# A change to a kernel

A Trainium2 kernel in raw Bass. Each change is traced through the code before it is run; then its result is given, and at the end why.

## The inputs

From the reference program:

~~~python
kernel_name = 'mk_xattn_ffn_d1_seqx_r8_1b0d84'
~~~

The reference program's inputs, by name, type and shape:

~~~text
x: float32 [64, 64, 256]
ctx_2048: float32 [64, 64, 256]
mask_BxSx4224_bf0: bool [64, 64, 528]
L0_xattn_wq: float32 [256, 256]
L0_xattn_wk: float32 [256, 256]
L0_xattn_wv: float32 [256, 256]
L0_xattn_wo: float32 [256, 256]
L0_ffn_router_weight: float32 [32, 256]
L0_ffn_w_gate: float32 [32, 256, 96]
L0_ffn_w_up: float32 [32, 256, 96]
L0_ffn_w_down: float32 [32, 96, 256]
L0_ffn_sw_gate: float32 [256, 512]
L0_ffn_sw_up: float32 [256, 512]
L0_ffn_sw_down: float32 [512, 256]
L0_ffn_sgate_w: float32 [256, 1]
~~~

## The kernel

This version passes the check below. Parts that the changes do not touch are left out, as marked.

~~~python
from contextlib import ExitStack
import numpy as np
import concourse.bass as bass
from concourse import mybir
ALU = mybir.AluOpType
ACT = mybir.ActivationFunctionType
AXIS = mybir.AxisListType
F32 = mybir.dt.float32
F32R = mybir.dt.float32r
BF16 = mybir.dt.bfloat16
F16 = mybir.dt.float16
I32 = mybir.dt.int32
U32 = mybir.dt.uint32
P = 128
D = 256
DC = D // P
SEQ = 64
EXPERTS = 32
# ... lines 19 to 27 left out
def build_xattn_moe(nc, x, ctx_t, wq_t, wk_t, wv, wo_t, router_t, w_gate_up, w_down,
# ... lines 29 to 31 left out
    blocks = tiles // 2
# ... lines 33 to 38 left out
    GT = 4
# ... lines 40 to 57 left out
    with ExitStack() as stack:
        def sb(name, shape, dt=F32):
            return stack.enter_context(nc.sbuf_tensor(name, shape, dt))
# ... lines 61 to 69 left out
            return which[:, n * 2 * D:(n + 1) * 2 * D].rearrange("p (j d) -> p j d", j=2)
        resid = sb("resid", [P, tiles, D])
        (hnt_rounded,) = under(("hnt_rounded", DC * tokens, F32R))
        hnt = sb("hnt", [P, DC, tokens])
        hn_hi = sb("hn_hi", [P, DC, GT * P], F32R)
        (gu_rounded,) = under(("gu_rounded", DC * EXPERTS * 2 * F, F32R))
        w_gu = sb("w_gu", [P, DC, EXPERTS, 2 * F])
        dead_gu = w_gu[:, :, :, :].rearrange("p c e f -> p (c e f)")
        scaled = [dead_gu[:, 1024 + 1024 * n:2048 + 1024 * n].rearrange("p (t d) -> p t d", t=4) for n in range(2)]
        hn_hi_last = gu_rounded[:, 0:DC * GT * P].rearrange("p (c t) -> p c t", c=DC)
        (ws_rounded,) = under(("ws_rounded", DC * 2 * FS, F32R))
        ws_gu = sb("ws_gu", [P, DC, 2 * FS])
# ... lines 82 to 87 stand in the diff
        plain, split = under(("att_plain", 12 * 512, F32), ("att_split", 4 * 512, F32R))
        hn_lo_all = hnt_rounded[:, :].rearrange("p (c t) -> p c t", c=DC)
        ws_lo = ws_rounded[:, :].rearrange("p (c e) -> p c e", c=DC)
        hn_hi_drain = plain_r[:, 3 * 512:5 * 512].rearrange("p (c t) -> p c t", c=DC)
        arena = sb("arena", [P, 8192])
        w_dn = arena[0:F, 0:EXPERTS * D].rearrange("f (e d) -> f e d", e=EXPERTS)
        picked = [arena[:, 2048 * n:2048 * n + 2048].rearrange("p (t k d) -> p t k d", t=2, k=TOP)
                  for n in range(YR)]
        xn, xn_r = by_tile(plain, 0), by_tile(plain_r, 0)
        values = [plain[:, 512 * at:512 * at + 1024].rearrange("p (q d) -> p q d", q=4) for at in (1, 7)]
        ctxt_sb = [by_chunk(plain, 3 + n) for n in range(2)]
        qt, kt = by_chunk(plain, 5), by_chunk(plain, 6)
        keys_of = [plain[:, 0:12 * 512].rearrange("p (n c t) -> p n c t", n=12, c=DC)[:, 3 + u:7:3 - u, :, :]
                   for u in range(2)]
        probs = plain[:, 9 * 512:9 * 512 + 256].rearrange("p (j s k) -> p j s k", j=2, s=2)
        probs_r = plain_r[:, 9 * 512:9 * 512 + 256].rearrange("p (j q) -> p j q", j=2)
        probst = plain[:, 10 * 512:10 * 512 + 256].rearrange("p (j q) -> p j q", j=2)
        xnt_hi, xnt_lo, ctxt_hi, ctxt_lo = (by_chunk(split, n) for n in range(4))
        wd_hi = plain_r[:, 5 * 512:7 * 512].rearrange("p (f d) -> p f d", f=FB)
        wd_lo = [plain_r[:, at:at + D] for at in (11 * 512, 11 * 512 + 256, 9 * 512 + 256, 10 * 512 + 256)]
        act_hi = split[:, 0:FB * 512].rearrange("p (f t) -> p f t", f=FB)
# ... lines 109 to 114 stand in the diff
        arena2 = sb("arena2", [P, 4096])
        w_hi = [by_chunk(w_hi_all, n) for n in range(4)]
        w_lo = [by_chunk(w_lo_all, n) for n in range(4)]
        gt = [arena2[:, 512 * n:512 * n + 512].rearrange("p (s c q) -> p s c q", s=2, c=DC)
              for n in range(2)]
        gu_copy = [hnt[:, s, 0:4 * DC * 2 * F].rearrange("p (q c f) -> p q c f", q=4, c=DC) for s in range(2)]
        dn_copy = act_t[0:F, :, :].rearrange("f b w -> f (b w)").rearrange("f (s q d) -> f s q d", s=2, q=4)
        down_e = [arena2[:, 1024 + 512 * n:1536 + 512 * n].rearrange("p (s d) -> p s d", s=2)
                  for n in range(DOWNS)]
        act_e = [arena2[:, 3072 + 192 * n:3264 + 192 * n].rearrange("p (s f) -> p s f", s=2)
                 for n in range(2)]
        act_e_r = [w_lo_all[:, 1024 + 192 * n:1216 + 192 * n].rearrange("p (s f) -> p s f", s=2)
# ... lines 127 to 151 left out
        logits = sb("logits", [P, tiles, EXPERTS + 1])
# ... lines 153 to 161 left out
        before = sb("before", [P, P], F16)
# ... lines 163 to 178 left out
        slot_no = sb("slot_no", [P, slot_tiles])
        count_ci = sb("count_ci", [EXPERTS, 1], I32)
        padded_ci = sb("padded_ci", [EXPERTS, 2], I32)
        padded_c = sb("padded_c", [EXPERTS, 2])
        last_c = sb("last_c", [EXPERTS, 2])
        ends_c = sb("ends_c", [EXPERTS, 2])
        starts_c = sb("starts_c", [EXPERTS, 2])
        shift_c = sb("shift_c", [EXPERTS, 2])
        meant = sb("meant", [P, 4, TOP])
        meant_both = sb("meant_both", [P, 4, 2, TOP])
        back_to = sb("back_to", [P, 4, 4, 2])
        back = sb("back", [P, slot_tiles], I32)
# ... lines 191 to 198 stand in the diff
        total_view = b_k[0:EXPERTS, 4:5]
        from_view, new_view = b_p[:, 0:columns], b_p[:, columns:2 * columns]
        gt_banks = (b_t, b_p)
        gu_views = [bank[:, 0:4 * F].rearrange("p (s f) -> p s f", s=2) for bank in (b_q, b_o)]
        down_banks = (b_k, b_y)
        act_banks = (b_v, b_s)
        gate_banks, up_banks, sum_banks = (b_q, b_s), (b_v, b_k), (b_y, b_o)
        last_banks = (b_y, b_v, b_o, b_q)
        LAST_ORDER = ((0, 0), (0, 2), (1, 0), (1, 2), (0, 1), (0, 3), (1, 1), (1, 3),
                      *((f, t) for t in range(GT) for f in range(2, FB)))
        drain_gates, drain_ups, drain_sums = (b_k, b_t), (b_v, b_s), (b_o, b_q)
        S = {n: sem(n) for n in (
            "consts", "dve_consts", "no_rows", "shared_w", "expert_w", "down_w",
            "x_stats", "x_moments", "log_ready", "rstd_ready", "h_log_ready", "h_rstd_ready", "xn_ready", "xnt_psum", "xnt_ready", "xnt_lo_ready",
            "w_hi_ready", "w_lo_ready", "wvo_psum", "ctxt_hi_ready", "ctxt_lo_ready", "c_psum", "c_ready",
# ... lines 214 to 220 stand in the diff
            "count_psum", "ends_psum", "table_psum", "route_dve", "route_act", "tables_ready",
            "turned_psum", "gt_ready", "worked_psum", "gate_e_ready", "act_e_ready",
            "act_et_ready", "down_ready",
            "gu_copied", "rounded", "ws_hi_ready", "ws_lo_ready", "hn_hi_ready", "hn_lo_ready", "dn_copied_act", "dn_copied_dve",
            "meant_ready", "meant_both_ready", "back_to_ready", "back_ready",
            "wd_hi_ready", "wd_lo_ready", "act_hi_ready", "act_lo_ready",
            "sg_psum", "su_psum", "silu_ready", "shared_act", "shared_psum", "unit_psum", "shared_added", "sums_scaled",
            "pick_step", "first_gates", "fold_step", "out_done")}
        w_in = [sem(f"{w}_in") for w in ("wq", "wk", "wv", "wo", "router")]
        x_in = [sem(f"x_in{u}") for u in range(2)]
        ctxt_in = [sem(f"ctxt_in{u}") for u in range(2)]
        rows_sent = [sem(f"rows_sent{u}") for u in range(RING)]
# ... lines 233 to 235 left out
        AMID, BEHIND = groups, EARLY
        POOL_CONSTS = 16
        IDENT_MADE = 5
        WARMING = 16
        GATED = 2 * GT
        DVE_CONSTS = 2
        MARK = {"padded": 7, "ends": 11, "from": 30, "gate_den": 32}
        def wait(eng, name, count):
            if count > 0:
                eng.wait_ge(S[name], count)
        def drained(n):
# ... lines 247 to 252 stand in the diff
            return resid[:, t, :]
        def group_of(which, g):
            return which[:, :, GT * P * g:GT * P * g + GT * P]
        def hi_of(g):
            if g == 1:
                return hn_hi_drain
            if g == EARLY + 2:
                return logits_rounded[:, :].rearrange("p (c t) -> p c t", c=DC)
            if g == EARLY + 3:
                return hn_hi_last
            return group_of(hn_lo_all, EARLY - 1) if g == EARLY else hn_hi[:, :, :]
# ... lines 264 to 290 left out
        def load_weight(eng, n):
            w, src = list(zip((*w_att, wr[:, :, :]), (wq_t, wk_t, wv, wo_t, router_t)))[n]
            eng.dma_start(w, src.rearrange("(c p) e -> p c e", p=P)).then_inc(w_in[n], 16)
        block = stack.enter_context(nc.Block())
        @block.sync
        def _(sp):
# ... lines 297 to 347 left out
            def first_rows(pair):
                first = column_of(pair)
                _, values = nc.values_load_multi_w_load_instructions(
                    tile_row[0:1, first:first + sum(8 if mixed(p) else 2 for p in range(pair, pair + 4))],
                    engines=[mybir.EngineType.SP], min_val=0, max_val=EXPERTS * tokens - QUARTER,
                    skip_runtime_bounds_check_because="a tile's first row is a row of an expert's "
                                                      "region, at most its count less a tile on")
# ... lines 355 to 359 left out
            for pair in range(pairs):
# ... lines 361 to 363 left out
                at = rows_at[column_of(pair) - column_of(pair - pair % 4):]
                wait(sp, "turned_psum", pair - RING + 1)
                wait(sp, "back_ready", (pair - RING) // 2 + 1)
                for n in range(2 * P // size):
                    s, q = divmod(n, P // size)
                    sp.dma_start(loaded[size * q:size * q + size, u, s, :].bitcast(F32), sent[bass.ds(at[n], size), :]) \
# ... lines 370 to 457 left out
        def _(act):
# ... lines 459 to 462 left out
            act.copy(ident_r[:, :], ident[:, :]).then_inc(S["rounded"], 1)
            act.copy(xn_r.rearrange("p j (c q) -> p (j c) q", c=DC),
                     ident[:, :].unsqueeze(1).broadcast_to([P, 2 * DC, P])).then_inc(S["rounded"], 1)
            act.copy(probs_r, ident[:, :].unsqueeze(1).broadcast_to([P, 2, P])).then_inc(S["rounded"], 1)
            def weight_hi(n):
                act.wait_ge(w_in[n], 16)
                act.copy(w_hi[n], w_att[n]).then_inc(S["w_hi_ready"], 1)
            def product_hi():
                act.wait_ge(S["wvo_psum"], 1)
                act.copy(w_hi[2].rearrange("p c e -> p (c e)"), b_o[:, :]).then_inc(S["w_hi_ready"], 1)
# ... lines 473 to 489 left out
            def split_act_hi(g, f):
# ... lines 491 to 493 left out
                act.copy(act_hi[:, f, :], act_t[:, f, :]).then_inc(S["act_hi_ready"], 1)
            def split_ws_hi(n):
# ... lines 496 to 498 left out
                act.copy(ws_hi[:, n // 2, piece], ws_gu[:, n // 2, piece]).then_inc(S["ws_hi_ready"], 1)
            def split_hn_hi(g):
                wait(act, "hnt_ready", 2 * g + 2)
# ... lines 502 to 507 left out
                act.copy(hi_of(g), group_of(hnt, g)).then_inc(S["hn_hi_ready"], 1)
# ... lines 509 to 519 left out
            def h_roots(b):
                inverse_roots(1, b, "h_moments_s", "hn_ready", "h_log_ready", "h_rstd_ready")
# ... lines 522 to 525 left out
            def number(b):
                wait(act, "hn_ready", b + 1)
                act.copy(rows[:, b % RING, :, D + 2 * TOP:ROW], place_no[:, 2 * b:2 * b + 2, :]) \
                    .then_inc(S["numbered"], 1)
            def name(b):
                wait(act, "top_idx_ready", b + 1)
                act.activation(rows[:, b % RING, :, D:D + TOP], top_idx[b % 2][:, :, 0:TOP].bitcast(I32),
                               ACT.Identity, bias=one[:, :]).then_inc(S["named_ready"], 1)
            def top_exps(b):
                wait(act, "top_diff_ready", b + 1)
                act.activation(top_exp[:, b % 2, :, :], top_exp[:, b % 2, :, :], ACT.Exp) \
                    .then_inc(S["top_exp_ready"], 1)
            for n in range(-1, blocks + 4):
                if there(n - 1):
                    b = n - 1
                    wait(act, "v_psum", b + 1)
                    for h in range(2):
# ... lines 543 to 553 stand in the diff
                    wait(act, "negmax_ready", b + 1)
                    for j in range(2):
                        last = act.activation(probs[:, j, :, :], scores[:, j, :, :], ACT.Exp,
                                              bias=negmax[:, j:j + 1], accum_out=rowsum[b % 2][:, j:j + 1])
                    last.then_inc(S["probs_ready"], 1)
                if there(n - 3):
                    number(n - 3)
                if n == blocks + 1:
                    act.preload_act_table_set("natural_log_exp_and_others")
                if there(n - 2):
                    h_roots(n - 2)
                if there(n - 3):
                    name(n - 3)
                if there(n - 1):
                    b = n - 1
                    wait(act, "c_psum", b + 1)
                    for h in range(2):
                        last = act.copy(values[b % 2][0:SEQ, h::2, :],
                                        b_y[SEQ * h:SEQ * h + SEQ, :].rearrange("p (j d) -> p j d", j=2))
                    last.then_inc(S["c_ready"], 1)
                if there(n):
                    wait(act, "q_psum", n + 1)
                    act.activation(qt.rearrange("p c t -> p (c t)"), b_q[:, :], ACT.Copy, scale=SCALE) \
                        .then_inc(S["qt_ready"], 1)
                if there(n):
                    wait(act, "k_psum", n + 1)
                    act.copy(kt.rearrange("p c t -> p (c t)"), b_k[:, :]).then_inc(S["kt_ready"], 1)
# ... lines 581 to 586 stand in the diff
                    wait(act, "probst_psum", n)
                    act.copy(probst.rearrange("p j q -> p (j q)"), b_p[:, 0:256]) \
                        .then_inc(S["probst_ready"], 1)
                if there(n):
                    act.wait_ge(ctxt_in[n % 2], 16 * (n // 2 + 1))
                    wait(act, "c_psum", n)
                    act.copy(ctxt_hi, ctxt_sb[n % 2]).then_inc(S["ctxt_hi_ready"], 1)
# ... lines 594 to 599 stand in the diff
                    if n - blocks == 2:
                        wait(act, "shared_psum", 1)
                    if n == blocks:
                        wait(act, "scores_psum", blocks)
                        act.copy(wd_hi, ws_d[:, :, :]).then_inc(S["wd_hi_ready"], 1)
                    for part in drained(n):
                        drain_silu(part)
                if there(n + 1):
                    wait(act, "v_psum", n + 1)
                    wait(act, "xnt_psum", n + 2)
                    act.copy(xnt_hi.rearrange("p c t -> p (c t)"), b_t[:, :]).then_inc(S["xnt_ready"], 1)
                    if n == -1:
                        weight_hi(1)
                        product_hi()
# ... lines 614 to 619 stand in the diff
                    split_hn_hi(0)
                if n == blocks:
                    split_hn_hi(1)
                if 0 <= n - blocks < FB - 1 and (n - blocks) // 2 in SPLIT_GROUPS:
                    for part in drained(n):
                        split_act_hi(part // FB, part % FB)
            for f in (2, 3):
                split_act_hi(1, f)
            wait(act, "logits_ready", blocks)
            act.activation(gate_den[:, GATED:tiles], logits[:, GATED:tiles, EXPERTS], ACT.Exp, scale=-1.0) \
                .then_inc(S["route_act"], 1)
            split_hn_hi(2)
            copied_e = {}
            def experts_to_copy(pair):
                first = column_of(pair)
                _, values = nc.values_load_multi_w_load_instructions(
                    tile_expert[0:1, first:first + 8], engines=[mybir.EngineType.Activation],
                    min_val=0, max_val=EXPERTS - 1,
                    skip_runtime_bounds_check_because="a tile's first row over the rows of a region "
                                                      "is the number of an expert")
                copied_e[pair] = values
            def copy_gate_up(pair, first, end):
# ... lines 642 to 645 left out
                for q in range(first, end):
                    last = act.copy(gu_copy[q // 4][:, q % 4, :, :],
# ... lines 648 to 666 left out
            def expert_gt(pair):
                wait(act, "worked_psum", pair - 1)
                wait(act, "turned_psum", pair + 1)
                act.copy(gt[pair % 2].rearrange("p s c q -> p (s c q)"), gt_banks[pair % 2][:, :]) \
# ... lines 671 to 676 left out
            def copy_down(pair, first):
# ... lines 678 to 681 left out
                for q in (first, first + 1):
                    last = act.copy(dn_copy[:, 1, q, :], w_dn[:, bass.ds(copied_e[pair][4 + q], 1), :]
                                    .rearrange("f e d -> f (e d)"))
                if first == 2:
# ... lines 686 to 725 left out
        def _(pe):
# ... lines 727 to 742 left out
            def shared_products(g, f, bank, first_column, done):
                at = first_column + P * f
                first = f == 0 and first_column == 0
                if first and g == 0:
                    pe.wait_ge(S["ws_lo_ready"], 2 * DC)
                if first:
                    wait(pe, "hn_hi_ready", g + 1)
                last = three_products(bank[:, :], False,
                                      lambda part, c: (ws_hi, ws_lo)[part][:, c, at:at + P],
                                      lambda part, c: (hi_of(g), group_of(hn_lo_all, g))[part][:, c, :],
                                      "hn_lo_ready" if first else None, g + 1)
# ... lines 754 to 812 left out
                    pe.wait_ge(S["w_lo_ready"], n + 1)
                wait(pe, "xnt_ready", b + 1)
                for m in range(DC):
                    last = three_products(bank[:, 256 * m:256 * m + 256], False,
                                          lambda part, c: w[part][:, c, P * m:P * m + P],
                                          lambda part, c: (xnt_hi, xnt_lo)[part][:, c, :],
                                          "xnt_lo_ready", b + 1)
                last.then_inc(S[name], 1)
            def turn_rows(n):
                b = n - 2
                wait(pe, "hn_ready", b + 1)
                wait(pe, "qt_ready", min(n + 1, blocks))
# ... lines 825 to 830 stand in the diff
                        last = pe.transpose(hnt_bank(n)[:, at:at + P].bitcast(F32R),
                                            loaded[:, b % RING, j, P * c:P * c + P], ident_r[:, :])
                last.then_inc(S["hnt_psum"], 1)
            for n in range(-1, blocks + 4):
                if there(n - 1):
                    b = n - 1
                    wait(pe, "ctxt_hi_ready", b + 1)
                    wait(pe, "c_ready", b)
                    if b == 0:
                        pe.wait_ge(S["w_lo_ready"], 4)
                    for j in range(2):
                        last = three_products(
                            b_y[:, 256 * j:256 * j + 256], True,
                            lambda part, c: (ctxt_hi, ctxt_lo)[part][:, c, P * j:P * j + P],
                            lambda part, c: (w_hi[3], w_lo[3])[part][:, c, :],
                            "ctxt_lo_ready", b + 1)
# ... lines 847 to 852 stand in the diff
                        pe.wait_ge(S["shared_w"], 16 * (DC + 1))
                    if n == blocks + 2:
                        wait(pe, "attended", blocks)
                        split_down(0, drain_sums)
                    for part in drained(n):
                        wait(pe, "silu_ready", part - 1)
                        shared_products(part // FB, part % FB, drain_gates[part % 2], 0, "sg_psum")
                if there(n):
                    wait(pe, "kt_ready", n)
                    projection(n, 1, b_k, "k_psum")
                    if there(n - 2):
                        turn_rows(n)
                if there(n - 1):
                    wait(pe, "probs_ready", n)
                    wait(pe, "pos_read", n - 3)
                    wait(pe, "logits_ready", n - 2)
                    for j in range(2):
                        last = pe.transpose(b_p[:, P * j:P * j + P].bitcast(F32R), probs_r[:, j, :],
# ... lines 871 to 890 left out
                if there(n + 1):
                    b = n + 1
                    if b == 0:
                        pe.wait_ge(w_in[2], 16)
                        pe.wait_ge(w_in[3], 16)
# ... lines 896 to 899 left out
                    for c in range(DC):
                        for j in range(2):
                            at = 256 * c + P * j
                            last = pe.transpose(b_t[:, at:at + P].bitcast(F32R),
# ... lines 904 to 907 left out
                if there(n):
# ... lines 909 to 913 left out
                    for j in range(2):
                        for c in range(DC):
                            for h in range(2):
                                at = P * j + SEQ * h
                                last = pe.matmul(scores[SEQ * h:SEQ * h + SEQ, j, :, :],
                                                 qt[:, c, at:at + SEQ], keys_of[u][:, :, c, at:at + SEQ],
# ... lines 920 to 922 left out
                if there(n - 1):
                    b = n - 1
                    u = b % 2
                    wait(pe, "attended", b)
                    if b == 0:
                        pe.wait_ge(S["w_lo_ready"], 3)
                    wait(pe, "probst_ready", b + 1)
                    wait(pe, "v_ready", b + 1)
                    wait(pe, "c_ready", b + 1)
                    for j in range(2):
                        for h in range(2):
                            part = slice(SEQ * h, SEQ * h + SEQ)
                            last = pe.matmul(b_o[part, 256 * j:256 * j + 256], probst[:, j, part],
                                             values[u][:, 2 * j + h, :], start=True, stop=True,
                                             tile_position=(0, SEQ * h))
# ... lines 938 to 953 stand in the diff
                    u = b % 2
                    wait(pe, "chosen_ready", b + 1)
                    wait(pe, "taken_ready", 2 * b + 1)
                    wait(pe, "pos_read", b)
                    pe.matmul(pos_bank, before[:, :], chosen[u][:, :, :].rearrange("p j e -> p (j e)"),
                              start=True, stop=False)
                    pe.matmul(pos_bank, ones_h[:, :], taken[u][:, :, :].rearrange("p j e -> p (j e)"),
                              start=False, stop=True).then_inc(S["pos_psum"], 1)
            def region_ends():
                pe.wait_ge(S["route_dve"], MARK["padded"])
                wait(pe, "silu_ready", 2 * FB)
                pe.matmul(ends_view, upto[:, :], padded_c[:, :], start=True, stop=True)
# ... lines 966 to 973 left out
            def expert_transpose(pair, signalled=False):
# ... lines 975 to 977 left out
                for s in range(2):
                    for c in range(DC):
                        at = 256 * s + P * c
                        last = pe.transpose(gt_banks[pair % 2][:, at:at + P].bitcast(F32R),
# ... lines 982 to 1005 left out
            def experts_of(pair):
                if mixed(pair):
                    return None
                first = column_of(pair)
                _, values = nc.values_load_multi_w_load_instructions(
                    tile_expert[0:1, first:first + 2], engines=[mybir.EngineType.PE],
                    min_val=0, max_val=EXPERTS - 1,
                    skip_runtime_bounds_check_because="a tile's first row over the rows of a region "
# ... lines 1014 to 1116 left out
        def _(dve):
# ... lines 1118 to 1128 left out
            def weight_lo(n):
                dve.wait_ge(S["w_hi_ready"], n + 1)
                dve.tensor_tensor(w_lo[n], w_att[n], w_hi[n].bitcast(F32), ALU.subtract) \
                    .then_inc(S["w_lo_ready"], 1)
            def product_lo():
                dve.wait_ge(S["w_hi_ready"], 3)
                dve.tensor_tensor(w_lo[2].rearrange("p c e -> p (c e)"), b_o[:, :],
                                  w_hi[2].bitcast(F32).rearrange("p c e -> p (c e)"), ALU.subtract) \
                    .then_inc(S["w_lo_ready"], 1)
            def normalize(b, mo, first, dst, done):
                for j in range(2):
                    last = dve.tensor_scalar(dst[:, j, 0:D], tile_of(2 * b + j), mo[:, j, 0:1],
                                             rstd[:, first + j:first + j + 1], ALU.subtract, ALU.mult)
                last.then_inc(S[done], 1)
            def split_ws_lo(n):
                wait(dve, "ws_hi_ready", n + 1)
                piece = slice(FS * (n % 2), FS * (n % 2) + FS)
                dve.tensor_tensor(ws_lo[:, n // 2, piece], ws_gu[:, n // 2, piece],
                                  ws_hi[:, n // 2, piece].bitcast(F32), ALU.subtract).then_inc(S["ws_lo_ready"], 1)
            def split_hn_lo(g):
                wait(dve, "hn_hi_ready", g + 1)
                wait(dve, "logits_psum", 2 * g + 2)
                dve.tensor_tensor(group_of(hn_lo_all, g), group_of(hnt, g), hi_of(g).bitcast(F32), ALU.subtract) \
                    .then_inc(S["hn_lo_ready"], 1)
            def split_act_lo(g, f):
                wait(dve, "act_hi_ready", split_until(g, f))
                dve.tensor_tensor(act_lo[:, f, :], act_t[:, f, :], act_hi[:, f, :].bitcast(F32), ALU.subtract) \
                    .then_inc(S["act_lo_ready"], 1)
            def split_wd_lo():
                dve.wait_ge(S["wd_hi_ready"], 1)
                for f in range(FB):
                    last = dve.tensor_tensor(wd_lo[f], ws_d[:, f, :], wd_hi[:, f, :].bitcast(F32), ALU.subtract)
# ... lines 1161 to 1166 left out
            def drain_mul(part):
                wait(dve, "silu_ready", part + 1)
                wait(dve, "su_psum", part + 1)
                place = act_t[:, part % FB, :]
                dve.tensor_tensor(place, drain_ups[part % 2][:, :], place, ALU.mult) \
                    .then_inc(S["shared_act"], 1)
            def drain_add(g):
                wait(dve, "shared_psum", g + 1)
                wait(dve, "first_gates", 3)
                for t in range(GT):
                    tile = tile_of(GT * g + t)
                    dve.scalar_tensor_tensor(
                        tile, drain_sums[t // 2][:, 256 * (t % 2):256 * (t % 2) + 256],
                        shared_gate[:, GT * g + t:GT * g + t + 1], tile, ALU.mult, ALU.add) \
                        .then_inc(S["shared_added"], 1)
            def scaled_add(g):
                wait(dve, "sums_scaled", g - BEHIND + 1)
                four = resid[:, GT * g:GT * g + GT, :]
                dve.tensor_tensor(four, four, scaled[g % 2], ALU.add).then_inc(S["shared_added"], GT)
            def shared_add(g):
                wait(dve, "shared_psum", sums_until(g) + 1)
                for t in range(GT):
# ... lines 1189 to 1193 left out
                    dve.scalar_tensor_tensor(
                        tile, view,
                        shared_gate[:, GT * g + t:GT * g + t + 1], tile, ALU.mult, ALU.add) \
                        .then_inc(S["shared_added"], 1)
            def weights_sum(b):
                wait(dve, "top_exp_ready", b + 1)
                wait(dve, "weights_ready", b)
                dve.tensor_reduce(top_sum[:, b % 2, :], top_exp[:, b % 2, :, :], AXIS.X,
                                  ALU.add).then_inc(S["top_sum_ready"], 1)
# ... lines 1203 to 1211 left out
            for n in range(-2, blocks + 5):
                if there(n - 1):
                    wait(dve, "ctxt_hi_ready", n)
                    dve.tensor_tensor(ctxt_lo, ctxt_sb[(n - 1) % 2], ctxt_hi.bitcast(F32), ALU.subtract) \
                        .then_inc(S["ctxt_lo_ready"], 1)
                if there(n):
                    wait(dve, "xnt_ready", n + 1)
                    dve.tensor_tensor(xnt_lo.rearrange("p c t -> p (c t)"), b_t[:, :],
                                      xnt_hi.bitcast(F32).rearrange("p c t -> p (c t)"), ALU.subtract) \
# ... lines 1221 to 1225 left out
                if there(n - 1):
# ... lines 1227 to 1229 left out
                    dve.tensor_reduce(negmax[:, :], scores, AXIS.XY, ALU.max, negate=True) \
                        .then_inc(S["negmax_ready"], 1)
                if there(n - 2):
# ... lines 1233 to 1235 left out
                    for j in range(2):
                        tile = tile_of(2 * b + j)
                        last = dve.scalar_tensor_tensor(tile, b_o[:, 256 * j:256 * j + 256],
                                                        rinv[b % 4][:, j:j + 1], tile, ALU.mult, ALU.add)
                    last.then_inc(S["attended"], 1)
                if there(n - 2):
                    wait(dve, "attended", n - 1)
                    row_stats(n - 2, h_stats, "h_stats_s")
                if n == blocks + 1:
                    wait(dve, "first_gates", 1)
                    dve.tensor_scalar(gate_den[:, 0:GATED], gate_den[:, 0:GATED], 1.0, None, ALU.add) \
# ... lines 1247 to 1252 stand in the diff
                    b = n - 4
                    whole = [P, 2, TOP, EXPERTS]
                    wait(dve, "slot_ready", b)
                    wait(dve, "logits_ready", min(b + 2, blocks))
                    wait(dve, "pos_psum", b + 1)
                    dve.tensor_tensor(slot_prod[:, :, :, :], onehot[:, :, :, :],
                                      pos_view.unsqueeze(2).broadcast_to(whole), ALU.mult) \
                        .then_inc(S["pos_read"], 1)
                if there(n - 2):
                    wait(dve, "hn_ready", n - 2)
                    row_moments(n - 2, h_stats, "h_stats_s", h_moments, "h_moments_s")
                if there(n - 4):
                    weights_inverse(n - 4)
                if there(n - 3):
                    b = n - 3
                    wait(dve, "logits_ready", b + 1)
                    for j in range(2):
                        last = dve.max(top_val[b % 2][:, j, :], logits[:, 2 * b + j, 0:EXPERTS])
# ... lines 1271 to 1273 left out
                    for j in range(2):
                        last = dve.max_index(top_idx[b % 2][:, j, :], top_val[b % 2][:, j, :],
                                             logits[:, 2 * b + j, 0:EXPERTS])
                    last.then_inc(S["top_idx_ready"], 1)
                    wait(dve, "weights_ready", b - 1)
                    dve.tensor_tensor(top_exp[:, b % 2, :, :], top_val[b % 2][:, :, 0:TOP],
                                      top_val[b % 2][:, :, 0:1].broadcast_to([P, 2, TOP]), ALU.subtract) \
                        .then_inc(S["top_diff_ready"], 1)
                if there(n - 4):
                    b = n - 4
                    wait(dve, "pos_read", b + 1)
                    with nc.allow_low_precision(reason="one whole number and zeros"):
                        dve.tensor_reduce(slot[:, 2 * b:2 * b + 2, :], slot_prod[:, :, :, :], AXIS.X,
                                          ALU.add).then_inc(S["slot_ready"], 1)
                if there(n - 4):
                    weights(n - 4)
                if there(n - 2):
# ... lines 1291 to 1297 left out
                    normalize(b, h_moments, 2, rows[:, u, :, :], "hn_ready")
# ... lines 1299 to 1322 left out
                if there(n - 3):
                    b = n - 3
                    wait(dve, "onehot_ready", b + 1)
                    with nc.allow_low_precision(reason="sums of 0 and 1, exact in float16"):
                        dve.tensor_reduce(chosen[b % 2][:, :, :],
                                          onehot[:, :, :, :].rearrange("p t k e -> p t e k"),
                                          AXIS.X, ALU.add).then_inc(S["chosen_ready"], 1)
                if there(n - 1):
                    wait(dve, "probs_ready", n)
                    wait(dve, "attended", n - 4)
                    dve.reciprocal(rinv[(n - 1) % 4][:, :], rowsum[(n - 1) % 2][:, :]) \
                        .then_inc(S["rinv_ready"], 1)
                if there(n - 3):
                    b = n - 3
                    wait(dve, "chosen_ready", b + 1)
                    wait(dve, "taken_ready", 2 * b)
                    dve.tensor_tensor(taken[b % 2][:, 1, :], taken[b % 2][:, 0, :],
                                      chosen[b % 2][:, 0, :], ALU.add).then_inc(S["taken_ready"], 1)
# ... lines 1341 to 1346 stand in the diff
                    split_hn_lo(0)
                if n == blocks:
                    split_wd_lo()
                if n == blocks + 1:
                    split_act_lo(0, 0)
                    split_act_lo(0, 1)
                    split_hn_lo(1)
                if n == blocks + 2:
                    drain_add(0)
                if n == blocks + 3:
                    split_act_lo(1, 0)
                    split_act_lo(1, 1)
# ... lines 1359 to 1374 left out
            n = made_by(dve.tensor_scalar(count_ci[:, :], count_view, region[:, :], float(QUARTER - 1),
                                          ALU.subtract, ALU.add))
# ... lines 1377 to 1382 left out
            made_by(dve.tensor_scalar(last_c[:, 0:1], count_view, float(P), region[:, :], ALU.subtract,
                                      ALU.max))
            made_by(dve.tensor_scalar(last_c[:, 1:2], count_view, float(QUARTER), region[:, :],
                                      ALU.subtract, ALU.max))
            made_by(dve.tensor_copy(padded_c[:, 0:1], padded_ci[:, 0:1]))
            made_by(dve.tensor_tensor(padded_c[:, 1:2], padded_ci[:, 1:2], padded_ci[:, 0:1],
                                      ALU.subtract), "padded")
# ... lines 1390 to 1393 left out
            made_by(dve.tensor_scalar(tile_no[:, wide], slot_no[0:EXPERTS, 0:whole_tiles], lane[:, :],
                                      float(P * whole_tiles), ALU.subtract, ALU.subtract))
            made_by(dve.tensor_scalar(tile_no[:, narrow], slot_no[0:EXPERTS, 0:4 * mixed_tiles], lane[:, :],
                                      QUARTER / P, ALU.subtract, ALU.mult))
            dve.wait_ge(S["ends_psum"], 1)
            made_by(dve.tensor_scalar(ends_c[:, :], ends_view, float(P * whole_tiles), None, ALU.subtract))
            after(made[0])
            n = made_by(dve.tensor_tensor(ends_c[:, 1:2], ends_c[:, 1:2], total_view, ALU.add), "ends")
            after(n)
            n = made_by(dve.tensor_tensor(starts_c[:, :], ends_c[:, :], padded_c[:, :], ALU.subtract))
            after(n)
            n = made_by(dve.tensor_scalar(shift_c[:, :], starts_c[:, :], region[:, :], None, ALU.subtract))
            after(n)
            made_by(dve.tensor_tensor(shift_c[:, 1:2], shift_c[:, 1:2], padded_c[:, 0:1], ALU.subtract))
# ... lines 1408 to 1411 left out
            made_by(dve.tensor_scalar(tile_at[:, wide], tile_no[:, wide], shift_c[:, 0:1], last_c[:, 0:1],
                                      ALU.subtract, ALU.min))
            made_by(dve.tensor_scalar(tile_at[:, narrow], tile_no[:, narrow], shift_c[:, 0:1], last_c[:, 1:2],
                                      ALU.subtract, ALU.min))
            made_by(dve.tensor_scalar(mixed_at[:, narrow], tile_no[:, narrow], shift_c[:, 1:2], last_c[:, 1:2],
                                      ALU.subtract, ALU.min))
# ... lines 1418 to 1423 left out
            made_by(dve.scalar_tensor_tensor(tile_new, tile_at, shift_c[:, 0:1], tile_no,
                                             ALU.add, ALU.subtract))
            n = made_by(dve.scalar_tensor_tensor(mixed_new[:, narrow], mixed_at[:, narrow], shift_c[:, 1:2],
                                                 tile_no[:, narrow], ALU.add, ALU.subtract))
            after(n)
            made_by(dve.tensor_tensor(mixed_at[:, narrow], mixed_at[:, narrow], mixed_here[:, narrow], ALU.mult))
            made_by(dve.scalar_tensor_tensor(tile_new[:, wide], tile_new[:, wide], float(P),
                                             tile_here[:, wide], ALU.add, ALU.mult))
            made_by(dve.scalar_tensor_tensor(tile_new[:, narrow], tile_new[:, narrow], float(QUARTER),
                                             tile_here[:, narrow], ALU.add, ALU.mult))
            n = made_by(dve.scalar_tensor_tensor(mixed_new[:, narrow], mixed_new[:, narrow], float(QUARTER),
                                                 mixed_here[:, narrow], ALU.add, ALU.mult))
            after(n)
            made_by(dve.tensor_tensor(tile_from[:, narrow], tile_from[:, narrow], mixed_at[:, narrow], ALU.add))
            made_by(dve.tensor_tensor(tile_new[:, narrow], tile_new[:, narrow], mixed_new[:, narrow], ALU.add),
# ... lines 1439 to 1457 left out
            for q in range(4):
                last = dve.tensor_scalar(lanes_mixed[quarter(q), :], lanes_after[quarter(q), :],
                                         float(QUARTER * q - F), None, ALU.add)
# ... lines 1461 to 1467 left out
            dve.tensor_scalar(tile_named, expert_of, 1.0, None, ALU.add) \
# ... lines 1469 to 1471 left out
            def owned(place, news, lanes, names):
                return dve.scalar_tensor_tensor(place, news, lanes, names, ALU.is_gt, ALU.mult)
# ... lines 1474 to 1488 left out
            late = slice(GATED, tiles)
            n = made_by(dve.tensor_scalar(gate_den[:, late], gate_den[:, late], 1.0, None, ALU.add))
# ... lines 1491 to 1523 left out
            def back_of(half, step):
                u = 2 * half % RING
                first = 4 * half
                meta = loaded[:, u:u + 2, :, D:ROW].bitcast(F32).rearrange("p u s w -> p (u s) w")
                if step == 0:
# ... lines 1529 to 1531 left out
                    dve.tensor_tensor(meant[:, :, :], meta[:, :, 0:TOP],
                                      tile_owner[:, first:first + 4].unsqueeze(2)
# ... lines 1534 to 1542 left out
                if step == 2:
                    wait(dve, "meant_both_ready", half + 1)
                    dve.tensor_reduce(back_to[:, half % 4, :, :], meant_both[:, :, :, :], AXIS.X, ALU.add) \
                        .then_inc(S["back_to_ready"], 1)
                if step == 3:
                    wait(dve, "back_to_ready", half + 1)
                    dve.tensor_tensor(back[:, first:first + 4], back_to[:, half % 4, :, 1],
                                      slot_no[:, first:first + 4], ALU.max) \
                        .then_inc(S["back_ready"], 1)
            def unit_add(t):
                wait(dve, "unit_psum", t + 1)
                tile = tile_of(GT * AMID + t)
                dve.scalar_tensor_tensor(tile, b_s[:, 0:256], shared_gate[:, GT * AMID + t:GT * AMID + t + 1],
                                         tile, ALU.mult, ALU.add).then_inc(S["shared_added"], 1)
            copied_e = {}
            def experts_to_copy(pair):
                first = column_of(pair)
                _, values = nc.values_load_multi_w_load_instructions(
                    tile_expert[0:1, first:first + 4], engines=[mybir.EngineType.DVE],
                    min_val=0, max_val=EXPERTS - 1,
                    skip_runtime_bounds_check_because="a tile's first row over the rows of a region "
                                                      "is the number of an expert")
                copied_e[pair] = values
            def copy_down(pair, first):
# ... lines 1567 to 1569 left out
                for q in (first, first + 1):
                    last = dve.tensor_copy(dn_copy[:, 0, q, :], w_dn[:, bass.ds(copied_e[pair][q], 1), :]
                                           .rearrange("f e d -> f (e d)"))
                if first == 2:
# ... lines 1574 to 1607 left out
            def fold(i, g):
# ... lines 1609 to 1611 left out
                dve.tensor_tensor(rows_t[:, :, 0:2, :], rows_t[:, :, 0:2, :], rows_t[:, :, 2:4, :], ALU.add) \
                    .then_inc(S["fold_step"], 1)
                wait(dve, "fold_step", 2 * i + 1)
                dve.tensor_tensor(rows_t[:, :, 0, :], rows_t[:, :, 0, :], rows_t[:, :, 1, :], ALU.add) \
# ... lines 1616 to 1618 left out
                dve.tensor_tensor(both, both, rows_t[:, :, 0, :], ALU.add).then_inc(S["pick_step"], 1)
# ... lines 1620 to 1669 left out
~~~

## The check

Each version is built for the chip and then run in the instruction-level simulator with its race detector on. The run must end, and the outputs must be finite and agree with the reference within bounds. A version can fail by a data race, a semaphore race, a deadlock, NaN or inf, wrong values, a read of memory that it has not written, or a refusal by the build. The simulator fills memory that was never written with NaN and refuses most reads of bytes that still belong to an earlier tile.

## Change 1, to the kernel above

~~~diff
--- before.py
+++ after.py
@@ -82,6 +82,7 @@
         ws_hi = sb("ws_hi", [P, DC, 2 * FS], F32R)
         ws_d = sb("ws_d", [P, FB, D])
         wr = sb("wr", [P, DC, EXPERTS + 1])
+        wr_split = sb("wr_split", [P, DC, 2 * (EXPERTS + 1)], F32R)
         ident = sb("ident", [P, P])
         ident_r = sb("ident_r", [P, P], F32R)
         (plain_r,) = under(("att_rounded", 12 * 512, F32R))
@@ -109,6 +110,8 @@
         (w_plain,) = under(("w_plain", 4 * 512, F32))
         (act_rounded,) = under(("act_rounded", FB * 512, F32R))
         act_lo = act_rounded[:, :].rearrange("p (f t) -> p f t", f=FB)
+        turned_parts = [[place[:, at + 512 * n:at + 512 * n + 512].rearrange("p (c t) -> p c t", c=DC) for n in range(2)]
+                        for place, at in ((act_rounded, 0), (plain_r, 512))]
         act_t = sb("act_t", [P, FB, 512])
         w_att = [by_chunk(w_plain, n) for n in range(4)]
         w_hi_all, w_lo_all = under(("w_hi_all", 4 * 512, F32R), ("w_lo_all", 4 * 512, F32R))
@@ -191,8 +194,8 @@
         psum = [stack.enter_context(nc.psum_tensor(f"bank{i}", [P, 512], F32)) for i in range(8)]
         b_t, b_q, b_k, b_v, b_s, b_p, b_o, b_y = psum
         scores = b_s[:, 0:256].rearrange("p (j s k) -> p j s k", j=2, s=2)
-        logit_view = b_p[:, 256:256 + 2 * (EXPERTS + 1)].rearrange("p (j e) -> p j e", j=2)
-        pos_bank = b_p[:, 324:324 + 2 * EXPERTS]
+        logit_view = b_p[:, 256:256 + 4 * (EXPERTS + 1)].rearrange("p (j e) -> p j e", j=2)
+        pos_bank = b_p[:, 388:388 + 2 * EXPERTS]
         pos_view = pos_bank.rearrange("p (j e) -> p j e", j=2)
         count_view = b_q[0:EXPERTS, 0:1]
         ends_view = b_k[0:EXPERTS, 0:2]
@@ -214,7 +217,7 @@
             "q_psum", "qt_ready", "k_psum", "kt_ready", "v_psum", "v_ready",
             "scores_psum", "negmax_ready", "probs_ready", "probst_psum", "probst_ready",
             "o_psum", "rinv_ready", "attended",
-            "h_stats_s", "h_moments_s", "hn_ready", "hnt_psum", "hnt_ready",
+            "h_stats_s", "h_moments_s", "hn_ready", "hnt_psum", "hnt_ready", "hnt_hi_ready", "hnt_lo_ready", "wr_hi_ready", "wr_lo_ready",
             "logits_psum", "logits_ready", "numbered", "named_ready", "breath", "top_val_ready", "top_idx_ready",
             "top_diff_ready", "top_exp_ready", "top_sum_ready", "top_inv_ready", "weights_ready",
             "onehot_ready", "chosen_ready", "taken_ready", "pos_psum", "pos_read", "slot_ready",
@@ -247,6 +250,8 @@
             return range(2 * (n - blocks), 2 * (n - blocks) + 2)
         def hnt_bank(n):
             return b_q if n < blocks else b_y
+        def turned_hi_lo(b):
+            return turned_parts[0 if b < blocks - 2 else 1]
         def there(b):
             return 0 <= b < blocks
         def tile_of(t):
@@ -543,11 +548,6 @@
                         last = act.copy(values[b % 2][SEQ:P, h::2, :],
                                         b_v[SEQ * h:SEQ * h + SEQ, :].rearrange("p (j d) -> p j d", j=2))
                     last.then_inc(S["v_ready"], 1)
-                if there(n - 3):
-                    b = n - 3
-                    wait(act, "logits_psum", b + 1)
-                    wait(act, "pos_psum", b)
-                    act.copy(logits[:, 2 * b:2 * b + 2, :], logit_view).then_inc(S["logits_ready"], 1)
                 if there(n - 1):
                     b = n - 1
                     wait(act, "rinv_ready", b - 1)
@@ -581,6 +581,9 @@
                 if there(n - 2):
                     b = n - 2
                     wait(act, "hnt_psum", b + 1)
+                    wait(act, "logits_psum", b)
+                    act.copy(turned_hi_lo(b)[0], hnt_bank(n)[:, :].rearrange("p (c t) -> p c t", c=DC)) \
+                        .then_inc(S["hnt_hi_ready"], 1)
                     act.copy(hnt[:, :, 256 * b:256 * b + 256],
                              hnt_bank(n)[:, :].rearrange("p (c t) -> p c t", c=DC)).then_inc(S["hnt_ready"], 1)
                 if there(n - 1):
@@ -594,6 +597,7 @@
                 if there(n - 3):
                     top_exps(n - 3)
                 if n == blocks:
+                    wait(act, "logits_ready", GATED // 2)
                     act.activation(gate_den[:, 0:GATED], logits[:, 0:GATED, EXPERTS], ACT.Exp, scale=-1.0) \
                         .then_inc(S["first_gates"], 1)
                 if 0 <= n - blocks < FB:
@@ -614,6 +618,9 @@
                         weight_hi(3)
                 if there(n + 2):
                     x_roots(n + 2)
+                if n == 0:
+                    act.wait_ge(w_in[4], 16)
+                    act.copy(wr_split[:, :, 0:EXPERTS + 1], wr[:, :, :]).then_inc(S["wr_hi_ready"], 1)
                 if 0 <= n - SPLIT_FROM < 2 * DC:
                     split_ws_hi(n - SPLIT_FROM)
                 if n == blocks - 3:
@@ -825,6 +832,7 @@
                 if n >= blocks:
                     wait(pe, "c_ready", blocks)
                     wait(pe, "hnt_ready", b)
+                    wait(pe, "hnt_lo_ready", b)
                 for c in range(DC):
                     for j in range(2):
                         at = 256 * c + P * j
@@ -847,6 +855,7 @@
                     last.then_inc(S["c_psum"], 1)
                 if there(n):
                     wait(pe, "hnt_ready", n - 2)
+                    wait(pe, "hnt_lo_ready", n - 2)
                     projection(n, 0, b_q, "q_psum")
                 if 0 <= n - blocks < FB:
                     if n == blocks:
@@ -938,16 +947,21 @@
                     last.then_inc(S["o_psum"], 1)
                 if there(n - 2):
                     b = n - 2
-                    wait(pe, "hnt_ready", b + 1)
+                    wait(pe, "hnt_hi_ready", b + 1)
                     wait(pe, "logits_ready", b)
                     wait(pe, "pos_read", b - 1)
                     if b == 0:
-                        pe.wait_ge(w_in[4], 16)
+                        pe.wait_ge(S["wr_lo_ready"], 1)
+                    first, rest = turned_hi_lo(b)
                     for j in range(2):
-                        at = 256 * b + P * j
                         for c in range(DC):
-                            last = pe.matmul(logit_view[:, j, :], hnt[:, c, at:at + P],
-                                             wr[:, c, :], start=(c == 0), stop=(c == DC - 1))
+                            pe.matmul(logit_view[:, j, :], first[:, c, P * j:P * j + P], wr_split[:, c, :],
+                                      start=(c == 0), stop=False)
+                    wait(pe, "hnt_lo_ready", b + 1)
+                    for j in range(2):
+                        for c in range(DC):
+                            last = pe.matmul(logit_view[:, j, 0:EXPERTS + 2], rest[:, c, P * j:P * j + P],
+                                             wr_split[:, c, 0:EXPERTS + 2], start=False, stop=(c == DC - 1))
                     last.then_inc(S["logits_psum"], 1)
                 if there(n - 3):
                     b = n - 3
@@ -1247,6 +1261,13 @@
                         .then_inc(S["first_gates"], 1)
                     wait(dve, "first_gates", 2)
                     dve.reciprocal(shared_gate[:, 0:GATED], gate_den[:, 0:GATED]).then_inc(S["first_gates"], 1)
+                if there(n - 3):
+                    b = n - 3
+                    wait(dve, "logits_psum", b + 1)
+                    wait(dve, "pos_psum", b)
+                    dve.tensor_reduce(logits[:, 2 * b:2 * b + 2, :],
+                                      logit_view.rearrange("p j (h e) -> p j e h", h=2), AXIS.X, ALU.add) \
+                        .then_inc(S["logits_ready"], 1)
                 if there(n - 4):
                     weights_sum(n - 4)
                 if there(n - 4):
@@ -1341,6 +1362,18 @@
                     wait(dve, "taken_ready", 2 * b + 1)
                     dve.tensor_tensor(taken[(b + 1) % 2][:, 0, :], taken[b % 2][:, 1, :],
                                       chosen[b % 2][:, 1, :], ALU.add).then_inc(S["taken_ready"], 1)
+                if there(n - 2):
+                    b = n - 2
+                    wait(dve, "hnt_hi_ready", b + 1)
+                    wait(dve, "logits_psum", b)
+                    first, rest = turned_hi_lo(b)
+                    dve.tensor_tensor(rest, hnt_bank(n)[:, :].rearrange("p (c t) -> p c t", c=DC), first.bitcast(F32),
+                                      ALU.subtract).then_inc(S["hnt_lo_ready"], 1)
+                if n == 1:
+                    dve.wait_ge(S["wr_hi_ready"], 1)
+                    dve.tensor_tensor(wr_split[:, :, EXPERTS + 1:2 * (EXPERTS + 1)], wr[:, :, :],
+                                      wr_split[:, :, 0:EXPERTS + 1].bitcast(F32), ALU.subtract) \
+                        .then_inc(S["wr_lo_ready"], 1)
                 if 0 <= n - SPLIT_FROM - 1 < 2 * DC:
                     split_ws_lo(n - SPLIT_FROM - 1)
                 if n == blocks - 2:
~~~

### Trace

1. The hunks, in order.
 - `wr_split`: new SBUF tensor, [P, 2, 66] F32R, 528 bytes a partition.
 - `turned_parts`: two hi/lo pairs of [P, 2, 256], over `act_rounded` columns 0:1024 and `plain_r` columns 512:1536.
 - PSUM views on `b_p`: `logit_view` is now 256:388 as [P, 2, 66]; `pos_bank` is now 388:452.
 - Semaphores `hnt_hi_ready`, `hnt_lo_ready`, `wr_hi_ready`, `wr_lo_ready`.
 - `turned_hi_lo(b)`: the first pair until b = blocks-3, then the second.
 - ACT: the logits copy is removed; a rounded copy of `hnt_bank(n)` is added, then the old copy to `hnt`; `logits_ready` wait before the first gates; `wr_split` high half at n = 0.
 - PE: two waits on `hnt_lo_ready`; the logits become two passes over j and c.
 - DVE: a `tensor_reduce` makes `logits`; two subtractions make the low halves.

2. Views. For j = 0 the columns are 256:322, for j = 1 322:388; pos is 388:452, below 512. The transposes of `probs_r` use 0:256. These do not overlap, and everything is one 2 KiB bank.

3. Operands and first writers of `wr_split`. ACT writes columns 0:33 at n = 0 after `w_in[4]` reaches 16. DVE writes 33:66 at n = 1 after `wr_hi_ready` 1. PE at b = 0 (n = 2) has `pe.wait_ge(S["wr_lo_ready"], 1)`, which covers both halves. The second pass takes 0:34, so column 33, the low part of expert 0, is also multiplied by `rest`. The reduction adds columns e and 33+e, so that term belongs to logit 0. The arithmetic intended is hi·hi + hi·lo + lo·hi. `tensor_reduce` has one PSUM input and writes fp32 to SBUF; the subtraction has one PSUM tensor input (`hnt_bank`) and one SBUF input. Both are legal.

4. Does a wait cycle appear? Trip n = 2, b = 0. PE turns rows into `b_q` and raises `hnt_psum` to 1. ACT waits for it, with `logits_psum` 0, and raises `hnt_hi_ready`, then `hnt_ready`. DVE waits `hnt_hi_ready` 1 and raises `hnt_lo_ready` to 1. PE's logits need `hnt_hi_ready` 1, then `hnt_lo_ready` 1. At n = 3 DVE reduces after `logits_psum` 1 and `pos_psum` 0. For a middle trip n, DVE waits `logits_psum` n-2, given by PE in trip n-1, and `pos_psum` n-3, given by PE in trip n-1. At n = blocks+2, b = blocks-1 is the last reduction, and PE gave it in trip blocks+1. No cycle among the printed lines.

5. The removed ACT block. Its waits `logits_psum` and `pos_psum` moved with it to DVE, and `logits_ready` keeps one increment per block. The ACT gate activation is no longer on the writer's engine, and `wait(act, "logits_ready", GATED // 2)` supplies 4. DVE's own `max` waits `logits_ready` b+1. The order within DVE trip n is reduction of n-3, then pos read of n-4, whose `logits_ready` n-2 that reduction meets.

6. Reuse of the pairs. ACT's write of `first` for b waits `logits_psum` b, so PE's previous reads ended; DVE's write of `rest` waits likewise. `act_lo` pieces 0 and 1 share columns 0:1024 and are written at n = blocks+1, where DVE has already waited `logits_psum` blocks-1, past the last use b = blocks-3. Columns 512:1536 of `plain_r` are `values[0]` in another dtype; ACT's first write there is after `hnt_psum` blocks-1. Where PE places that late `turn_rows` is in a left-out line, so this overlap is not closed here.

7. Bank use around the turned block. ACT issues two reads of `b_q`; the first raises `hnt_hi_ready`. DVE's subtraction then reads `b_q` with nothing ordering it against ACT's second read into `hnt`. The Trainium skill's PSUM page says that reads by two different engines of the same bank and quadrant collide, reads against reads included. On silicon this is a hazard. Whether the check's detector counts two reads as a conflict is not settled by the code. PE's next write of the bank is ordered behind both, by `hnt_ready` n-2 and `hnt_lo_ready` n-2 ahead of `projection(n, 0, b_q, ...)`.

8. The written bits in `b_p`. The old loop finished j = 0 (c = 0 with start, c = 1) before j = 1 started. The new first pass is `start=(c == 0), stop=False` for j = 0, then j = 1; the second pass is `start=False` for both. Question: does the j = 0 group survive the j = 1 start?
 By the PSUM page of the Trainium skill, a first matmul clears the bits, not the data, of the whole 2 KiB bank in the quadrants it writes. The output has 128 partitions, so all four quadrants. With b = 0:
 - j = 0, c = 0, start: bits of the bank clear, columns 256:322 written, bits set.
 - j = 0, c = 1: bits set, so it adds.
 - j = 1, c = 0, start: bits of the whole bank clear, 256:322 included; 322:388 written and set.
 - j = 1, c = 1: adds.
 - second pass, j = 0, c = 0, `start=False` on 256:290: bits clear, so `rest`·`wr_split` overwrites the finished hi·hi sums.
 - j = 0, c = 1: adds to that small value.
 - second pass, j = 1: bits of 322:356 are set, so both add correctly.
 PE issue order is enough here, as that page says PSUM writes land in issue order.

9. Size of the error. For every even tile, column e for e = 0..32 holds only the low part of h times the high weights, and adding columns 33+e restores only hi·lo (expert 0's low product is also lost). The main product is gone, leaving logits near zero. This happens on every block. Top-k, its weights and the shared gate (column 32, through Exp of -logit, about one half) are all wrong for half of the tokens. The values stay finite: stale columns 290:322 keep their data, and routing takes any valid expert choice.

10. Other bank users: each transpose and `pos` group in `b_p` lies outside the logits sequence in PE order, so they neither cause nor mend the clear. A `hnt_lo_ready` wait between passes changes no bits.

11. Weighing. The cleared group of step 8 is certain on every schedule, and by the PSUM page the chip raises no error for it. The unordered pair of reads in step 7 would stop the run earlier if reported, but it is two reads and only possible as a report. Step 6 leaves one overlap resting on unseen lines. The forecast is finite but wrong logits for half of the tiles, giving outputs outside the bounds.

Verdict before the run: it gives wrong values (chance of passing: 4 in 100).

### Result

The version failed with a data race.

~~~text
PsumBankConflict: PSUM bank conflict (core 0): DVE READ(bank1) and the earlier Activation READ(bank1) both use PSUM bank 1, partitions 0-31, and nothing orders them: the earlier instruction is Activation instruction #47 and engine DVE is only synchronized with Activation instructions through #46.
Prior Instruction I-3725 : ACT TensorCopy out=[dt.float32@hnt_set:[[8192, 128], [4096, 2], [1, 256]]] in=[dt.float32@bank1_set:[[512, 128], [1, 512]]]  update:S[hnt_ready]++1
Current Instruction I-13188 : DVE TensorTensor wait:S[hnt_hi_ready]>=1 out=[dt.float32r@act_rounded_set+512:[[2048, 128], [1, 512]]] in=[dt.float32@bank1_set:[[512, 128], [1, 512]], dt.float32@act_rounded_set:[[2048, 128], [1, 512]]] op=AluOpType.subtract  update:S[hnt_lo_ready]++1
~~~

## Trying a fix

Step 7: bank1 is `b_q`; Activation #47 is the copy into `hnt`, and `hnt_hi_ready` covers only #46. The subtraction must also wait for `hnt_ready`. Step 8's clear of the j = 0 group remains, so here each j is to finish before the next start.

~~~diff
--- before.py
+++ after.py
@@ -958,6 +958,5 @@
                             pe.matmul(logit_view[:, j, :], first[:, c, P * j:P * j + P], wr_split[:, c, :],
                                       start=(c == 0), stop=False)
-                    wait(pe, "hnt_lo_ready", b + 1)
-                    for j in range(2):
+                        wait(pe, "hnt_lo_ready", b + 1)
                         for c in range(DC):
                             last = pe.matmul(logit_view[:, j, 0:EXPERTS + 2], rest[:, c, P * j:P * j + P],
@@ -1367,4 +1366,5 @@
                     wait(dve, "hnt_hi_ready", b + 1)
                     wait(dve, "logits_psum", b)
+                    wait(dve, "hnt_ready", b + 1)
                     first, rest = turned_hi_lo(b)
                     dve.tensor_tensor(rest, hnt_bank(n)[:, :].rearrange("p (c t) -> p c t", c=DC), first.bitcast(F32),
~~~

The subtraction now follows both ACT reads of the bank, for `b_q` and `b_y` alike. ACT raises `hnt_ready` directly after `hnt_hi_ready` with no wait between, so no cycle appears. Each j now runs its high and low products before the next start clears bits; the repeated `hnt_lo_ready` wait is already met for j = 1. No space is added. The overlap left open in step 6 and other left-out users of these places remain the risk. Chance of passing: 82 in 100.

The patched version passed the check.

The run confirms that both hunks together pass; neither was run alone, and the patched version was not run on a chip. The `hnt_ready` wait cures the unordered reads. The kept `hnt_hi_ready` wait is redundant, since ACT increments it first. Given up: DVE's subtraction beside ACT's second copy, and the high products of j = 1 ahead of the low half. Reading `hnt` in SBUF instead would keep DVE off the bank.

## Why change 1 failed

The rule is the PSUM page's of the Trainium skill: two engines on one bank and quadrant collide, reads against reads included. The check applies it. Before the change, the printed lines have only ACT's copy into `hnt` reading the turned rows in this bank, so no second reader needed an order.

A chip can be harmed too: where the two reads overlap in time, the skill measures ScalarE-read with VectorE-read raising `PSUM_COLLISION`, and colliding readers mostly get wrong data.

The trace in hindsight. Step 7 found the very pair, then set it aside: "Whether the check's detector counts two reads as a conflict is not settled by the code." The skill page it cited says that reads against reads collide, and the check treats a bank conflict as a race. Step 11 then ranked the pair as "only possible as a report". In fact the only wait on ACT's copies there, `wait(dve, "hnt_hi_ready", b + 1)`, is met by the first copy alone, so the lack of order holds on every schedule. It is also met first here: the run stopped at the subtraction.

Step 8 holds by the skill's written-bits rule. It was not seen in a run, since the race stopped the version first and the patched version finishes both passes of one j before the next start. Step 1 miscounts one thing: the diff gives PE three waits on `hnt_lo_ready`, not two, the third being between the passes.

To carry over. When a semaphore stands on the first of two accesses of a PSUM bank by one engine, check whether the engine it releases reads or writes the same bank and quadrant with nothing ordering it against the second. Two reads count as a conflict there.
